# A change to a kernel

A Trainium2 kernel in Tile for eight cores. Each change is traced through the code before it is run; then its result is given, and at the end why.

## The inputs

From the reference program:

~~~python
kernel_name = 'mk_xattn_ffn_d1_seqx_r4_c6fb13'
~~~

The reference program's inputs, by name, type and shape, before any split over the cores:

~~~text
x: bfloat16 [4, 512, 256]
ctx_1024: bfloat16 [4, 1024, 256]
L0_xattn_Wq: bfloat16 [256, 256]
L0_xattn_bq: bfloat16 [256]
L0_xattn_Wo: bfloat16 [256, 256]
L0_xattn_bo: bfloat16 [256]
L0_ffn_wg1: bfloat16 [256, 64]
L0_ffn_bg1: bfloat16 [64]
L0_ffn_wg2: bfloat16 [64, 40]
L0_ffn_bg2: bfloat16 [40]
L0_ffn_We: bfloat16 [20, 256, 256]
L0_ffn_be: bfloat16 [20, 256]
~~~

## The kernel

This version passes the check below.

~~~python
from contextlib import ExitStack
import concourse.bass as bass
import concourse.tile as tile
from concourse import mybir
BF = mybir.dt.bfloat16
F32 = mybir.dt.float32
AF = mybir.ActivationFunctionType
OP = mybir.AluOpType
ET = mybir.EngineType
E = 20
def input_shard_spec():
    return {
        "x": (("core_a", "core_b"), None, None),
        "ctx_1024": (("core_a", "core_b"), None, None),
        "L0_xattn_Wq": ("hbm", None),
        "L0_xattn_bq": ("hbm",),
    }
def kernel(tc, ins, outs):
    nc = tc.nc
    ins = {k: v[tuple(slice(None) for _ in v.shape)] for k, v in ins.items()}
    x, ctx = ins["x"], ins["ctx_1024"]
    out = outs[0]
    with ExitStack() as es:
        cp = es.enter_context(tc.sbuf_pool(name="const", bufs=1))
        wp = es.enter_context(tc.sbuf_pool(name="work", bufs=2))
        pp = es.enter_context(tc.sbuf_pool(name="pexp", bufs=4))
        ps_o = es.enter_context(tc.psum_pool(name="ps_o", bufs=1))
        ps_t = es.enter_context(tc.psum_pool(name="ps_t", bufs=1))
        ps_e = es.enter_context(tc.psum_pool(name="ps_e", bufs=2))
        ps_s_stack = es.enter_context(ExitStack())
        ps_s = ps_s_stack.enter_context(tc.psum_pool(name="ps_s", bufs=2))
        es.enter_context(tc.manual_schedule(engines={ET.PE, ET.Activation, ET.DVE, ET.Pool, ET.SP}))
        V, A, P, T = nc.vector, nc.scalar, nc.gpsimd, nc.tensor
        x_sb = cp.tile([128, 4, 256], BF, name="x_sb")
        wq_sb = cp.tile([128, 256], BF, name="wq_sb")
        ctx_sb = cp.tile([128, 8, 256], BF, name="ctx_sb")
        cr = ctx[0].rearrange("(p n) d -> p n d", n=8)
        wo_sb = cp.tile([128, 2, 256], BF, name="wo_sb")
        xo_sb = cp.tile([128, 2, 256], BF, name="xo_sb")
        we_sb = cp.tile([128, E, 2, 256], BF, name="we_sb")
        wer = ins["L0_ffn_We"].rearrange("e (p k) o -> p e k o", k=2)
        bq_c = cp.tile([128, 1], BF, name="bq_c")
        bo_b = cp.tile([128, 256], BF, name="bo_b")
        wg1_sb = cp.tile([128, 2, 128], BF, name="wg1_sb")
        bg1_c = cp.tile([128, 1], BF, name="bg1_c")
        wg2_sb = cp.tile([128, E], BF, name="wg2_sb")
        bg2_b = cp.tile([128, E], BF, name="bg2_b")
        be_sb = cp.tile([128, 256], BF, name="be_sb")
        ident = cp.tile([128, 128], BF, name="ident")
        msk = cp.tile([128, 8], F32, name="msk")
        vt = cp.tile([128, 8, 8, 18], BF, name="vt")
        eps = cp.tile([128, 1], F32, name="eps")
        c128 = cp.tile([128, 128], BF, name="c128")
        gbp = [cp.tile([128, 128], BF, name=f"gbp{c}") for c in range(2)]
        xr = x[0].rearrange("(p n) d -> p n d", n=4)
        nc.sync.dma_start(out=x_sb[:, 0:2], in_=xr[:, 0:2])
        nc.scalar.dma_start(out=x_sb[:, 2:4], in_=xr[:, 2:4])
        nc.sync.dma_start(out=wq_sb[:], in_=ins["L0_xattn_Wq"])
        nc.scalar.dma_start(out=ctx_sb[:, 0:4], in_=cr[:, 0:4])
        nc.sync.dma_start(out=ctx_sb[:, 4:8], in_=cr[:, 4:8])
        A.preload_act_table_set("natural_log_exp_and_others")
        nc.sync.dma_start(out=bq_c[:], in_=ins["L0_xattn_bq"].unsqueeze(1))
        nc.sync.dma_start(out=wo_sb[:], in_=ins["L0_xattn_Wo"].rearrange("(n p) d -> p n d", p=128))
        warm = cp.tile([128, 512], BF, name="warm")
        V.memset(warm[:], 0.0)
        V.memset(eps[:], 1e-5)
        V.memset(c128[:], 1.0 / 128)
        P.memset(ident[:], 1.0)
        P.affine_select(out=ident[:], in_=ident[:], pattern=[[1, 128]], base=0, channel_multiplier=-1,
                        compare_op=OP.is_equal, fill=0.0)
        P.memset(msk[:], 1.0)
        P.affine_select(out=msk[:], in_=msk[:], pattern=[[-16, 8]], base=0,
                        channel_multiplier=1, compare_op=OP.is_ge, fill=0.0)
        P.affine_select(out=msk[:], in_=msk[:], pattern=[[16, 8]], base=15,
                        channel_multiplier=-1, compare_op=OP.is_ge, fill=0.0)
        P.memset(vt[:, :, :, 16:18], 1.0)
        hmask = cp.tile([128, 128], BF, name="hmask")
        P.tensor_copy(out=hmask[:].rearrange("p (h e) -> p h e", e=16), in_=msk[:].unsqueeze(2).broadcast_to([128, 8, 16]))
        mhalf = cp.tile([128, 1], F32, name="mhalf")
        P.memset(mhalf[:], -0.5)
        P.memset(wg1_sb[:], 0.0)
        P.memset(wg2_sb[:], 0.0)
        P.memset(be_sb[:], 0.0)
        P.memset(bg1_c[:], 0.0)
        for c in range(2):
            P.memset(gbp[c][:], 0.0)
        nc.sync.dma_start(out=bo_b[:], in_=ins["L0_xattn_bo"].unsqueeze(0).broadcast_to([128, 256]))
        pid = nc.sync.partition_id()
        nc.sync.dma_start(out=xo_sb[:],
                          in_=x[0].rearrange("(u c p) d -> p u c d", u=2, p=128)[:, bass.ds(pid % 2, 1)])
        nc.sync.dma_start(out=wg1_sb[:, :, 0:64], in_=ins["L0_ffn_wg1"].rearrange("(p k) h -> p k h", k=2))
        nc.sync.dma_start(out=bg1_c[0:64], in_=ins["L0_ffn_bg1"].unsqueeze(1))
        nc.sync.dma_start(out=wg2_sb[0:64], in_=ins["L0_ffn_wg2"][:, 0:E])
        nc.sync.dma_start(out=bg2_b[:], in_=ins["L0_ffn_bg2"][0:E].unsqueeze(0).broadcast_to([128, E]))
        nc.sync.dma_start(out=be_sb[0:E], in_=ins["L0_ffn_be"][:, :])
        for i in range(4):
            nc.sync.dma_start(out=we_sb[:, 5 * i:5 * i + 5], in_=wer[:, 5 * i:5 * i + 5])
        pwarm = [ps_s.tile([128, 512], F32, name="s") for _ in range(2)]
        for i in range(6):
            T.matmul(pwarm[i % 2][:], warm[:, 0:128], warm[:], start=True, stop=True)
        wqT = cp.tile([128, 2, 128], BF, name="wqT")
        ctxT = cp.tile([128, 2, 1024], BF, name="ctxT")
        kT = cp.tile([128, 1024], BF, name="kT")
        bq_f = cp.tile([128, 1], F32, name="bq_f")
        xn = cp.tile([128, 4, 256], BF, name="xn")
        xnT = [cp.tile([128, 2, 256], BF, name=f"xnT{a}") for a in range(2)]
        qT = cp.tile([128, 512], BF, name="qT")
        qp = cp.tile([128, 8, 512], BF, name="qp")
        st = wp.tile([128, 4, 6], F32, name="st")
        mv = wp.tile([128, 4, 2], F32, name="mv")
        lnv = wp.tile([128, 4], F32, name="lnv")
        r1 = wp.tile([128, 4], F32, name="r1")
        pcs = {}
        def ctx_tp(hf):
            pc = ps_e.tile([128, 2, 512], BF, name="pe")
            for n in range(4 * hf, 4 * hf + 4):
                for k in range(2):
                    T.transpose(pc[:, k, (n % 4) * 128:(n % 4 + 1) * 128], ctx_sb[:, n, k * 128:(k + 1) * 128],
                                ident[:])
            pcs[hf] = pc
        def ctx_ev(hf):
            if hf == 0:
                A.copy(out=ctxT[:, :, 0:512], in_=pcs[0][:])
            else:
                V.tensor_copy(out=ctxT[:, :, 512:1024], in_=pcs[1][:])
        def k_half(hf):
            pk = ps_o.tile([128, 512], F32, name="po")
            for k in range(2):
                T.matmul(pk[:], wqT[:, k], ctxT[:, k, hf * 512:(hf + 1) * 512], start=k == 0, stop=k == 1)
            dst = kT[:, hf * 512:(hf + 1) * 512]
            if hf == 0:
                A.activation(out=dst, in_=pk[:], func=AF.Identity, bias=bq_f[:])
            else:
                V.tensor_scalar(out=dst, in0=pk[:], scalar1=bq_f[:], scalar2=None, op0=OP.add)
        def v_half(hf):
            pv = ps_t.tile([128, 4, 128], BF, name="pt")
            for n in range(4):
                T.transpose(pv[:, n], kT[:, (4 * hf + n) * 128:(4 * hf + n + 1) * 128], ident[:])
            V.tensor_copy(out=vt[:, 4 * hf:4 * hf + 4, :, 0:16], in_=pv[:].rearrange("p n (h e) -> p n h e", e=16))
        pt = ps_t.tile([128, 2, 128], BF, name="pt")
        for k in range(2):
            T.transpose(pt[:, k], wq_sb[:, k * 128:(k + 1) * 128], ident[:])
        px = [ps_s.tile([128, 2, 256], BF, name="s") for _ in range(2)]
        for a in range(2):
            for n in (2 * a, 2 * a + 1):
                V.bn_stats(out=st[:, n], in_=x_sb[:, n])
            for n in (2 * a, 2 * a + 1):
                V.bn_aggr(out=mv[:, n], in_=st[:, n])
            if a == 1:
                A.copy(out=wqT[:], in_=pt[:])
            A.activation(out=lnv[:, 2 * a:2 * a + 2], in_=mv[:, 2 * a:2 * a + 2, 1], func=AF.Ln, bias=eps[:])
            A.activation(out=r1[:, 2 * a:2 * a + 2], in_=lnv[:, 2 * a:2 * a + 2], func=AF.Exp, scale=-0.5)
        def xn_tile(n):
            V.tensor_scalar(out=xn[:, n], in0=x_sb[:, n], scalar1=mv[:, n, 0:1], scalar2=r1[:, n:n + 1],
                            op0=OP.subtract, op1=OP.mult)
        def xn_t(n):
            for k in range(2):
                T.transpose(px[n // 2][:, k, (n % 2) * 128:(n % 2 + 1) * 128], xn[:, n, k * 128:(k + 1) * 128],
                            ident[:])
        for n in range(4):
            xn_tile(n)
        V.tensor_copy(out=bq_f[:], in_=bq_c[:])
        ctx_tp(0)
        ctx_ev(0)
        xn_t(0)
        xn_t(1)
        V.tensor_copy(out=xnT[0][:], in_=px[0][:])
        xn_t(2)
        xn_t(3)
        V.tensor_copy(out=xnT[1][:], in_=px[1][:])
        ctx_tp(1)
        pq = [ps_t.tile([128, 256], F32, name="pt"), ps_e.tile([128, 256], F32, name="pe")]
        for a in range(2):
            for k in range(2):
                T.matmul(pq[a][:], wqT[:, k], xnT[a][:, k], start=k == 0, stop=k == 1)
            if a == 0:
                k_half(0)
        for a in range(2):
            V.tensor_scalar(out=qp[:, 0, 256 * a:256 * a + 256], in0=pq[a][:], scalar1=bq_f[:], scalar2=msk[:, 0:1],
                            op0=OP.add, op1=OP.mult)
        stiles, ptiles, potiles = {}, {}, {}
        def S(u):
            h, kp = divmod(u, 4)
            s = ps_s.tile([128, 2, 512], F32, name="s")
            for g in range(2):
                kc = 2 * kp + g
                T.matmul(s[:, g], kT[:, kc * 128:(kc + 1) * 128], qp[:, h], start=True, stop=True)
            stiles[u] = s
        def EXP(u):
            p = pp.tile([128, 2, 512], BF, name="p")
            A.activation(out=p[:], in_=stiles.pop(u)[:], func=AF.Exp, scale=0.25)
            ptiles[u] = p
        def AV(u):
            h, kp = divmod(u, 4)
            if kp == 0:
                potiles[h] = ps_o.tile([128, 4, 17], F32, name="po")
            po, p = potiles[h], ptiles.pop(u)
            for g in range(2):
                for n in range(4):
                    T.matmul(po[:, n], p[:, g, n * 128:(n + 1) * 128], vt[:, 2 * kp + g, h, 0:17],
                             start=(kp == 0 and g == 0 and n == 0), stop=(kp == 3 and g == 1 and n == 3),
                             skip_group_check=True)
        att2 = cp.tile([128, 2, 9, 4, 16], BF, name="att")
        att = att2[:, 0]
        P.memset(att2[:, :, 8], 0.0)
        P.memset(att2[:, 1, 0:8], 0.0)
        sel = {}
        attT = [cp.tile([128, 2, 128], BF, name=f"attT{c}") for c in range(2)]
        def norm(h):
            po = potiles.pop(h)
            rz = wp.tile([128, 4], F32, name="rz")
            V.reciprocal(out=rz[:], in_=po[:, :, 16])
            V.tensor_tensor(out=att[:, h], in0=po[:, :, 0:16],
                            in1=rz[:].unsqueeze(2).broadcast_to([128, 4, 16]), op=OP.mult)
        def att_t(h, nh):
            pt = ps_t.tile([128, 128], BF, name="pt")
            src = att2[:].rearrange("p s h n d -> p (s h n d)")[:, bass.ds(sel["pe"] * 576 + 64 * h, 128)]
            T.transpose(pt[:], src, ident[:])
            for hh in range(nh):
                for jj in range(2):
                    src = pt[64 * hh:64 * hh + 64].rearrange("p (r a b) -> p b a r", a=2, b=2)[:, jj]
                    hl = (h + hh) % 4
                    V.tensor_copy(out=attT[h // 4][64 * jj:64 * jj + 64, :, 32 * hl:32 * hl + 32], in_=src)
        woT = cp.tile([128, 2, 256], BF, name="woT")
        bg1_f = cp.tile([128, 1], F32, name="bg1_f")
        y_bf = [cp.tile([128, 256], BF, name=f"y{c}") for c in range(2)]
        R = [dict(), dict()]
        def wo_t():
            pt = ps_t.tile([128, 2, 256], BF, name="pt")
            for a in range(2):
                for n in range(2):
                    T.transpose(pt[:, a, n * 128:(n + 1) * 128], wo_sb[:, n, 128 * a:128 * a + 128], ident[:])
            V.tensor_copy(out=woT[:], in_=pt[:])
        def late_consts():
            V.tensor_copy(out=bg1_f[:], in_=bg1_c[:])
        def pw_pre(c, pool, name):
            pw = pool.tile([128, 256], F32, name=name)
            T.matmul(pw[:], ident[:], xo_sb[:, c], start=True, stop=False, skip_group_check=True)
            T.matmul(pw[:], c128[:], bo_b[:], start=False, stop=False, skip_group_check=True)
            R[c]["pw"] = pw
        def wo(c):
            for a in range(2):
                T.matmul(R[c]["pw"][:], attT[c][:, a], woT[:, a], start=False, stop=a == 1, skip_group_check=True)
        def ln_stats(c):
            pw = R[c]["pw"]
            st2 = wp.tile([128, 6], F32, name="st2")
            mv2 = wp.tile([128, 2], F32, name="mv2")
            V.bn_stats(out=st2[:], in_=pw[:])
            V.bn_aggr(out=mv2[:], in_=st2[:])
            r2 = wp.tile([128, 1], F32, name="r2")
            if c == 0:
                ve = wp.tile([128, 1], F32, name="ve")
                V.tensor_scalar(out=ve[:], in0=mv2[:, 1:2], scalar1=1e-5, scalar2=None, op0=OP.add)
                P.tensor_tensor(out=r2[:], in0=ve[:], in1=mhalf[:], op=OP.pow)
            else:
                lv2 = wp.tile([128, 1], F32, name="lv2")
                A.activation(out=lv2[:], in_=mv2[:, 1:2], func=AF.Ln, bias=eps[:])
                A.activation(out=r2[:], in_=lv2[:], func=AF.Exp, scale=-0.5)
            R[c].update(mv=mv2, r2=r2)
        def ln_apply(c):
            xf = wp.tile([128, 256], BF, name="xf")
            V.tensor_scalar(out=xf[:], in0=R[c]["pw"][:], scalar1=R[c]["mv"][:, 0:1], scalar2=R[c]["r2"][:],
                            op0=OP.subtract, op1=OP.mult)
            R[c]["xf"] = xf
        def x1_copy(c):
            x1 = cp.tile([128, 256], F32, name=f"x1{c}")
            if c == 0:
                V.tensor_copy(out=x1[:], in_=R[c]["pw"][:])
            else:
                A.copy(out=x1[:], in_=R[c]["pw"][:])
            R[c]["x1"] = x1
        def xf_t(c):
            pt = ps_t.tile([128, 2, 128], BF, name="pt")
            xfr = R[c]["xf"][:].rearrange("p (a k) -> p k a", k=2)
            for k in range(2):
                T.transpose(pt[:, k], xfr[:, k], ident[:])
            xfT = cp.tile([128, 2, 128], BF, name=f"xfT{c}")
            V.tensor_copy(out=xfT[:], in_=pt[:])
            R[c]["xfT"] = xfT
        def h_mm(c):
            ph = ps_t.tile([128, 128], F32, name="pt")
            for k in range(2):
                T.matmul(ph[:], wg1_sb[:, k], R[c]["xfT"][:, k], start=k == 0, stop=k == 1)
            R[c]["ph"] = ph
        def gelu(c):
            gT = wp.tile([128, 128], BF, name="gT")
            A.activation(out=gT[:], in_=R[c]["ph"][:], func=AF.Gelu, bias=bg1_f[:])
            R[c]["gT"] = gT
        def logits(c):
            pl = ps_t.tile([128, E], F32, name="pt")
            T.matmul(pl[:], c128[:], bg2_b[:], start=True, stop=False)
            T.matmul(pl[:], R[c]["gT"][:], wg2_sb[:], start=False, stop=True)
            m8 = wp.tile([128, 8], F32, name="m8")
            V.max(out=m8[:], in_=pl[:])
            nm_ = wp.tile([128, 1], F32, name="nm")
            V.tensor_scalar(out=nm_[:], in0=m8[:, 0:1], scalar1=(-1.0 if c == 0 else -0.5), scalar2=None, op0=OP.mult)
            mk = wp.tile([128, E], F32, name="mk")
            V.tensor_scalar(out=mk[:], in0=pl[:], scalar1=m8[:, 1:2], scalar2=None, op0=OP.is_ge)
            R[c].update(pl=pl, m8=m8, nm=nm_, mk=mk)
        def sm_exp(c):
            ex = wp.tile([128, E], F32, name="ex")
            es_ = wp.tile([128, 1], F32, name="es")
            A.activation(out=ex[:], in_=R[c]["pl"][:], func=AF.Exp, bias=R[c]["nm"][:], accum_out=es_[:])
            R[c].update(ex=ex, es=es_)
        def sm_tanh(c):
            tn = wp.tile([128, E], F32, name="tn")
            A.activation(out=tn[:], in_=R[c]["pl"][:], func=AF.Tanh, scale=0.5, bias=R[c]["nm"][:])
            om = wp.tile([128, E], F32, name="om")
            V.tensor_scalar(out=om[:], in0=tn[:], scalar1=-1.0, scalar2=1.0, op0=OP.mult, op1=OP.add)
            V.reciprocal(out=om[:], in_=om[:])
            ex = wp.tile([128, E], F32, name="ex")
            es_ = wp.tile([128, 1], F32, name="es")
            V.scalar_tensor_tensor(out=ex[:], in0=tn[:], scalar=1.0, in1=om[:], op0=OP.add, op1=OP.mult,
                                   accum_out=es_[:])
            R[c].update(ex=ex, es=es_)
        def gates(c):
            r = R[c]
            rs = wp.tile([128, 1], F32, name="rs")
            V.reciprocal(out=rs[:], in_=r["es"][:])
            gt = wp.tile([128, E], F32, name="gt")
            V.scalar_tensor_tensor(out=gt[:], in0=r["ex"][:], scalar=rs[:], in1=r["mk"][:], op0=OP.mult, op1=OP.mult)
            r.update(gt=gt)
        def gb_copy(c):
            V.tensor_copy(out=gbp[c][:, 0:E], in_=R[c]["gt"][:])
        def gb_t(c):
            pt = ps_t.tile([128, 128], BF, name="pt")
            T.transpose(pt[:], gbp[c][:], ident[:])
            gbT = wp.tile([128, 128], BF, name="gbT")
            if c == 0:
                V.tensor_copy(out=gbT[:], in_=pt[:])
            R[c].update(gbT=gbT, gpt=pt)
        U = [cp.tile([128, E, 256], BF, name=f"U{c}") for c in range(2)]
        acc = [cp.tile([128, 256], F32, name=f"acc{i}") for i in range(3)]
        py = {}
        def ex_mm(c, e2, pool, nm):
            pe = pool.tile([128, 512], F32, name=nm)
            for k in range(2):
                T.matmul(pe[:], R[c]["xfT"][:, k], we_sb[:, 2 * e2:2 * e2 + 2, k], start=k == 0, stop=k == 1)
            return pe
        def ev_plain(c, e2, pe, eng):
            dst = U[c][:, 2 * e2:2 * e2 + 2].rearrange("p e o -> p (e o)")
            if eng is A:
                A.copy(out=dst, in_=pe[:])
            else:
                V.tensor_copy(out=dst, in_=pe[:])
        def ev_gated(c, e2, pe):
            for j in range(2):
                e = 2 * e2 + j
                A.activation(out=U[c][:, e], in_=pe[:, 256 * j:256 * j + 256], func=AF.Copy,
                             scale=R[c]["gt"][:, e:e + 1])
        def stt(c, e, src, dst, add):
            V.scalar_tensor_tensor(out=dst, in0=src, scalar=R[c]["gt"][:, e:e + 1], in1=add, op0=OP.mult, op1=OP.add)
        def add_in(c, es_, lhs):
            for e in es_:
                T.matmul(py[c][:], lhs(e), U[c][:, e], start=False, stop=False, skip_group_check=True)
        def be_in(c):
            t = ps_o.tile([128, 256], F32, name="po")
            T.matmul(t[:], R[c]["gbT"][:], be_sb[:], start=True, stop=False, skip_group_check=True)
            py[c] = t
        first = [True]
        def sttA(src, e):
            stt(0, e, src, acc[0][:], R[0]["x1"][:] if first[0] else acc[0][:])
            first[0] = False
        def exA_evac(e2):
            ev_plain(0, e2, ex_mm(0, e2, ps_e, "pe"), V)
        def exA_UV(e2):
            for j in range(2):
                sttA(U[0][:, 2 * e2 + j], 2 * e2 + j)
        accp = cp.tile([128, 256], F32, name="accp")
        tmpp = cp.tile([128, 256], F32, name="tmpp")
        def exA_U1(e):
            P.tensor_scalar(out=accp[:] if e == 0 else tmpp[:], in0=U[0][:, e], scalar1=R[0]["gt"][:, e:e + 1],
                            scalar2=None, op0=OP.mult)
            if e:
                P.tensor_tensor(out=accp[:], in0=accp[:], in1=tmpp[:], op=OP.add)
        def exA_U(e2):
            for j in range(2):
                exA_U1(2 * e2 + j)
        def exA_gated(e2):
            pe = ex_mm(0, e2, ps_e, "pe")
            for j in range(2):
                sttA(pe[:, 256 * j:256 * j + 256], 2 * e2 + j)
        def qp_mask(h):
            V.tensor_scalar(out=qp[:, h], in0=qT[:], scalar1=msk[:, h:h + 1], scalar2=None, op0=OP.mult)
        sq = cp.tile([128, 3, 512], BF, name="sq")
        nrm = cp.tile([128, 3], F32, name="nrm")
        flag = cp.tile([128, 1], mybir.dt.int32, name="flag")
        def g_sq(i):
            src = qT[:] if i == 0 else kT[:, 512 * i - 512:512 * i]
            V.tensor_scalar(out=sq[:, i], in0=src, scalar1=1e9, scalar2=-1e9, op0=OP.min, op1=OP.max)
            V.tensor_tensor(out=sq[:, i], in0=sq[:, i], in1=sq[:, i], op=OP.mult)
        def g_mm(i):
            ps = ps_e.tile([128, 512], F32, name="pe")
            T.matmul(ps[:], hmask[:], sq[:, i], start=True, stop=True)
            V.reduce_max(out=nrm[:, i:i + 1], in_=ps[:], axis=mybir.AxisListType.X)
        def g_flag():
            k2 = wp.tile([128, 1], F32, name="k2")
            V.tensor_tensor(out=k2[:], in0=nrm[:, 1:2], in1=nrm[:, 2:3], op=OP.max)
            b1 = wp.tile([128, 1], F32, name="b1")
            V.tensor_tensor(out=b1[:], in0=nrm[:, 0:1], in1=k2[:], op=OP.mult)
            V.tensor_scalar(out=b1[:], in0=b1[:], scalar1=65536.0, scalar2=None, op0=OP.is_gt)
            bad = cp.tile([128, 1], BF, name="bad")
            V.scalar_tensor_tensor(out=bad[:], in0=k2[:], scalar=1e8, in1=b1[:], op0=OP.is_gt, op1=OP.max)
            R[0]["bad"] = bad
        def g_flag2():
            ps = ps_t.tile([128, 1], F32, name="pt")
            T.matmul(ps[:], c128[:], R[0]["bad"][:], start=True, stop=True)
            V.tensor_scalar(out=flag[:], in0=ps[:], scalar1=0.0, scalar2=None, op0=OP.is_gt)
        def guard():
            fl = nc.values_load(flag[0:1, 0:1], min_val=0, max_val=1,
                                skip_runtime_bounds_check_because="the flag is a comparison result, 0 or 1")
            sel["pe"] = fl
            with tc.If(fl != 0, preferred_fallthrough_block=False):
                for h in range(4, 8):
                    qp_mask(h)
                with tc.For_i(0, 32, 1) as i:
                    mx = wp.tile([128, 2], F32, name="mx")
                    sc = [ps_e.tile([128, 512], F32, name="pe") for _ in range(2)]
                    for a in range(2):
                        T.matmul(sc[a][:], qp[:].rearrange("p h q -> p (h q)")[:, bass.ds(i * 128, 128)],
                                 kT[:, 512 * a:512 * a + 512], start=True, stop=True)
                        V.reduce_max(out=mx[:, a:a + 1], in_=sc[a][:], axis=mybir.AxisListType.X)
                    nmx = wp.tile([128, 1], F32, name="nmx")
                    V.tensor_tensor(out=nmx[:], in0=mx[:, 0:1], in1=mx[:, 1:2], op=OP.max)
                    V.tensor_scalar(out=nmx[:], in0=nmx[:], scalar1=-0.25, scalar2=None, op0=OP.mult)
                    ep = wp.tile([128, 8, 128], BF, name="ep")
                    for a in range(2):
                        A.activation(out=ep[:, 4 * a:4 * a + 4].rearrange("p c k -> p (c k)"), in_=sc[a][:],
                                     func=AF.Exp, scale=0.25, bias=nmx[:])
                    pt = ps_t.tile([128, 8, 128], BF, name="pt")
                    for kc in range(8):
                        T.transpose(pt[:, kc], ep[:, kc], ident[:])
                    eT = wp.tile([128, 8, 128], BF, name="eT")
                    V.tensor_copy(out=eT[:], in_=pt[:])
                    vh = wp.tile([128, 8, 17], BF, name="vh")
                    V.tensor_copy(out=vh[:], in_=vt[:].rearrange("p c h e -> p c (h e)")[:, :, bass.ds((i // 4) * 18, 17)])
                    o = ps_e.tile([128, 17], F32, name="pe")
                    for kc in range(8):
                        T.matmul(o[:], eT[:, kc], vh[:, kc], start=kc == 0, stop=kc == 7)
                    rz = wp.tile([128, 1], F32, name="rzs")
                    V.reciprocal(out=rz[:], in_=o[:, 16:17])
                    V.tensor_scalar(out=att2[:].rearrange("p s h n d -> p (s h n d)")[:, bass.ds(i * 16 + 576, 16)],
                                    in0=o[:, 0:16], scalar1=rz[:], scalar2=None, op0=OP.mult)
        fill = {u: [] for u in range(32)}
        pre = {u: [] for u in range(32)}
        def at(u, f, *a):
            fill[u].append(lambda: f(*a))
        for h, u in ((2, 4), (3, 8), (4, 11), (5, 12), (6, 13), (7, 14)):
            at(u, qp_mask, h)
        for i in range(3):
            at(i + 1, g_sq, i)
            at(i + 3, g_mm, i)
        at(6, g_flag)
        at(7, wo_t)
        at(8, g_flag2)
        at(9, late_consts)
        at(10, guard)
        at(12, att_t, 0, 2)
        at(15, pw_pre, 0, ps_e, "pe")
        at(16, att_t, 2, 2)
        at(17, wo, 0)
        at(17, ln_stats, 0)
        at(17, ln_apply, 0)
        at(18, x1_copy, 0)
        at(20, xf_t, 0)
        at(21, h_mm, 0)
        at(22, lambda: A.preload_act_table_set("gelu_and_others"))
        at(22, gelu, 0)
        at(22, lambda: A.preload_act_table_set("natural_log_exp_and_others"))
        at(22, exA_evac, 0)
        at(22, exA_evac, 1)
        at(22, logits, 0)
        at(22, exA_evac, 2)
        at(22, exA_evac, 3)
        at(24, sm_exp, 0)
        at(24, gates, 0)
        at(24, gb_copy, 0)
        at(24, exA_U, 0)
        at(24, exA_gated, 4)
        at(25, att_t, 4, 2)
        at(26, exA_gated, 5)
        at(26, exA_U, 1)
        at(28, exA_U, 2)
        at(28, exA_U1, 7)
        at(30, gb_t, 0)
        at(29, att_t, 6, 1)
        at(29, lambda: sttA(U[0][:, 6], 6))
        ctx_ev(1)
        S(0)
        for a in range(2):
            V.tensor_scalar(out=qT[:, 256 * a:256 * a + 256], in0=pq[a][:], scalar1=bq_f[:], scalar2=None, op0=OP.add)
            if a == 0:
                k_half(1)
                S(1)
                v_half(0)
        fill[0].append(lambda: v_half(1))
        fill[0].append(lambda: qp_mask(1))
        for u in range(32):
            EXP(u)
            for f in pre[u]:
                f()
            if u + 2 < 32:
                S(u + 2)
            AV(u)
            if u % 4 == 3:
                norm(u // 4)
            for f in fill[u]:
                f()
        ps_s_stack.close()
        ps_w = es.enter_context(tc.psum_pool(name="ps_w", bufs=1, reuse_waits="tile"))
        ps_x = es.enter_context(tc.psum_pool(name="ps_x", bufs=3, reuse_waits="tile"))
        p7 = ex_mm(0, 7, ps_x, "px")
        ev_gated(0, 7, p7)
        att_t(7, 1)
        pw_pre(1, ps_w, "pw")
        p8 = ex_mm(0, 8, ps_x, "px")
        ev_gated(0, 8, p8)
        wo(1)
        p6 = ex_mm(0, 6, ps_x, "px")
        p9 = ex_mm(0, 9, ps_e, "pe")
        ln_stats(1)
        A.preload_act_table_set("gelu_and_others")
        sttA(p6[:, 0:256], 12)
        ln_apply(1)
        sttA(p9[:, 256:512], 19)
        be_in(0)
        add_in(0, range(14, 18), lambda e: ident[:])
        for i in range(3):
            T.matmul(p8[:, 0:256], warm[:, 0:128], warm[:, 0:256], start=True, stop=True)
        xf_t(1)
        h_mm(1)
        sttA(p9[:, 0:256], 18)
        sttA(p6[:, 256:512], 13)
        P.tensor_tensor(out=acc[2][:], in0=acc[0][:], in1=accp[:], op=OP.add)
        B = {}
        def mmB(e2, pool, name):
            B[e2] = ex_mm(1, e2, pool, name)
        def D_build(es_):
            for e in es_:
                V.tensor_scalar(out=D[:, e], in0=ident[:], scalar1=R[1]["gt"][:, e:e + 1], scalar2=None, op0=OP.mult)
        def add_D(es_):
            add_in(1, es_, lambda e: D[:, e])
        def add_I(es_):
            add_in(1, es_, lambda e: ident[:])
        fB = [True, True]
        def sttB(e2):
            for j in range(2):
                e = 2 * e2 + j
                src = B[e2][:, 256 * j:256 * j + 256]
                if j == 1 and fB[1]:
                    V.tensor_scalar(out=accB[1][:], in0=src, scalar1=R[1]["gt"][:, e:e + 1], scalar2=None, op0=OP.mult)
                else:
                    stt(1, e, src, accB[j][:], R[1]["x1"][:] if fB[j] else accB[j][:])
                fB[j] = False
        D = cp.tile([128, 8, 128], BF, name="D")
        accB = [cp.tile([128, 256], F32, name=f"accB{i}") for i in range(3)]
        gelu(1)
        mmB(0, ps_e, "pe")
        ev_plain(1, 0, B[0], A)
        logits(1)
        mmB(1, ps_e, "pe")
        mmB(2, ps_x, "px")
        V.tensor_tensor(out=y_bf[0][:], in0=acc[2][:], in1=py[0][:], op=OP.add)
        sm_tanh(1)
        ev_plain(1, 1, B[1], A)
        mmB(3, ps_x, "px")
        ev_plain(1, 2, B[2], A)
        x1_copy(1)
        mmB(4, ps_x, "px")
        gates(1)
        gb_copy(1)
        ev_plain(1, 3, B[3], A)
        mmB(5, ps_e, "pe")
        gb_t(1)
        ev_gated(1, 4, B[4])
        mmB(6, ps_e, "pe")
        D_build(range(0, 4))
        V.tensor_copy(out=R[1]["gbT"][:], in_=R[1]["gpt"][:])
        D_build(range(4, 8))
        mmB(7, ps_x, "px")
        ev_gated(1, 6, B[6])
        mmB(8, ps_w, "pw")
        mmB(9, ps_x, "px")
        sttB(5)
        ev_gated(1, 8, B[8])
        be_in(1)
        add_D(range(0, 8))
        add_I((8, 9))
        sttB(7)
        sttB(9)
        add_I((12, 13, 16, 17))
        V.tensor_tensor(out=accB[2][:], in0=accB[0][:], in1=accB[1][:], op=OP.add)
        V.tensor_tensor(out=y_bf[1][:], in0=accB[2][:], in1=py[1][:], op=OP.add)
        ev = cp.tile([128, 2, 8, 256], BF, name="ev")
        ov = out[:, :, :].rearrange("b s d -> (b s) d").rearrange("(r n p) d -> p n r d", r=8, p=128)
        with tc.collective(replica_groups=[list(range(8))], shared_outs=[ev[:]], sems=2) as cc:
            for c in range(2):
                cc.remote_dma_broadcast_einops(ev[:, c], y_bf[c][:], remote_sem=cc.sems[c], repeat="R p f -> S p R f")
            for c in range(2):
                cc.wait_inc(cc.sems[c], 16, acquire=[ev[:, c]])
                nc.sync.dma_start(out=ov[:, c], in_=ev[:, c])
~~~

## The check

Each version is built for the chip and then run in the instruction-level simulator with its race detector on. The run must end, and the outputs must be finite and agree with the reference within bounds. A version can fail by a data race, a semaphore race, a deadlock, NaN or inf, wrong values, a read of memory that it has not written, or a refusal by the build. The simulator fills memory that was never written with NaN and refuses most reads of bytes that still belong to an earlier tile. Tile gives a tile its slot at its first write; tiles of one tag take their slots in the order in which the code first writes them, while other ready work may be reordered; a deadlock over slots is found when the kernel is built. The race detector takes semaphore waits and drains, with what follows from them, as order. Queue order serves between TensorE's matmuls and transposes, except in the row-tile case below; on another engine it does not order a compute instruction's write after an earlier compute instruction's read, whatever the distance. It also counts as data races, when nothing orders them, two engines on one PSUM bank and 32-partition quadrant, reads included; two matmuls from different row tiles of one tiling mode into one bank and quadrant; and two Pool instructions in which different Q7 cores both read or both write the same 16 partitions, the cores being counted from each operand's start partition. A wait on an engine's compute instruction covers its earlier compute instructions. Most reads of SBUF or PSUM bytes last written under another tensor's name are refused, padding included.

## Change 1, to the kernel above

~~~diff
--- before.py
+++ after.py
@@ -231,6 +231,46 @@
                 for n in range(2):
                     T.transpose(pt[:, a, n * 128:(n + 1) * 128], wo_sb[:, n, 128 * a:128 * a + 128], ident[:])
             V.tensor_copy(out=woT[:], in_=pt[:])
+        woTc = cp.tile([128, 2, 256], BF, name="woTc")
+        xoc = cp.tile([128, 256], BF, name="xoc")
+        boc = cp.tile([128, 256], BF, name="boc")
+        stc = cp.tile([128, 4, 6], F32, name="stc")
+        mvc = cp.tile([128, 4, 2], F32, name="mvc")
+        def center(i):
+            src = (woT[:, 0], woT[:, 1], xo_sb[:, 1], bo_b[:])[i]
+            dst = (woTc[:, 0], woTc[:, 1], xoc[:], boc[:])[i]
+            V.bn_stats(out=stc[:, i], in_=src)
+            V.bn_aggr(out=mvc[:, i], in_=stc[:, i])
+            P.tensor_scalar(out=dst, in0=src, scalar1=mvc[:, i, 0:1], scalar2=None, op0=OP.subtract)
+        def pc_mm(lhs, rhs, first=False):
+            for k in range(2):
+                T.matmul(R[1]["pc"][:, k], lhs.rearrange("p (m k) -> p k m", k=2)[:, k], rhs,
+                         start=first and k == 0, stop=False, skip_group_check=True)
+        def pc_pre():
+            R[1]["pc"] = ps_o.tile([128, 2, 128], F32, name="po")
+            pc_mm(xoc[:], ident[:], True)
+            pc_mm(boc[:], c128[:])
+        def pc_wo():
+            for a in range(2):
+                pc_mm(woTc[:, a], attT[1][:, a])
+            xcT = cp.tile([128, 2, 128], BF, name="xfT1")
+            A.copy(out=xcT[:], in_=R[1]["pc"][:])
+            R[1]["xfT"] = xcT
+        def g_mm1():
+            pg = ps_t.tile([128, 64], F32, name="pt")
+            for k in range(2):
+                T.matmul(pg[:], R[1]["xfT"][:, k], wg1_sb[:, k, 0:64], start=k == 0, stop=k == 1)
+            G = wp.tile([128, 64], BF, name="G")
+            A.copy(out=G[:], in_=pg[:])
+            R[1]["G"] = G
+        def dr_build():
+            Dr = wp.tile([128, 128], BF, name="Dr")
+            V.tensor_scalar(out=Dr[:], in0=ident[:], scalar1=R[1]["r2"][:], scalar2=None, op0=OP.mult)
+            R[1]["Dr"] = Dr
+        def h_mm1():
+            ph = ps_t.tile([64, 128], F32, name="pt")
+            T.matmul(ph[:], R[1]["G"][:], R[1]["Dr"][:], start=True, stop=True)
+            R[1]["ph"] = ph
         def late_consts():
             V.tensor_copy(out=bg1_f[:], in_=bg1_c[:])
         def pw_pre(c, pool, name):
@@ -248,14 +288,7 @@
             V.bn_stats(out=st2[:], in_=pw[:])
             V.bn_aggr(out=mv2[:], in_=st2[:])
             r2 = wp.tile([128, 1], F32, name="r2")
-            if c == 0:
-                ve = wp.tile([128, 1], F32, name="ve")
-                V.tensor_scalar(out=ve[:], in0=mv2[:, 1:2], scalar1=1e-5, scalar2=None, op0=OP.add)
-                P.tensor_tensor(out=r2[:], in0=ve[:], in1=mhalf[:], op=OP.pow)
-            else:
-                lv2 = wp.tile([128, 1], F32, name="lv2")
-                A.activation(out=lv2[:], in_=mv2[:, 1:2], func=AF.Ln, bias=eps[:])
-                A.activation(out=r2[:], in_=lv2[:], func=AF.Exp, scale=-0.5)
+            P.tensor_scalar(out=r2[:], in0=mv2[:, 1:2], scalar1=1e-5, scalar2=-0.5, op0=OP.add, op1=OP.pow)
             R[c].update(mv=mv2, r2=r2)
         def ln_apply(c):
             xf = wp.tile([128, 256], BF, name="xf")
@@ -284,12 +317,13 @@
             R[c]["ph"] = ph
         def gelu(c):
             gT = wp.tile([128, 128], BF, name="gT")
-            A.activation(out=gT[:], in_=R[c]["ph"][:], func=AF.Gelu, bias=bg1_f[:])
+            n = 128 if c == 0 else 64
+            A.activation(out=gT[0:n], in_=R[c]["ph"][:], func=AF.Gelu, bias=bg1_f[0:n])
             R[c]["gT"] = gT
         def logits(c):
             pl = ps_t.tile([128, E], F32, name="pt")
             T.matmul(pl[:], c128[:], bg2_b[:], start=True, stop=False)
-            T.matmul(pl[:], R[c]["gT"][:], wg2_sb[:], start=False, stop=True)
+            T.matmul(pl[:], R[c]["gT"][0:64], wg2_sb[0:64], start=False, stop=True)
             m8 = wp.tile([128, 8], F32, name="m8")
             V.max(out=m8[:], in_=pl[:])
             nm_ = wp.tile([128, 1], F32, name="nm")
@@ -322,6 +356,17 @@
             r.update(gt=gt)
         def gb_copy(c):
             V.tensor_copy(out=gbp[c][:, 0:E], in_=R[c]["gt"][:])
+        def gates1():
+            r = R[1]
+            rs = wp.tile([128, 1], F32, name="rs")
+            V.reciprocal(out=rs[:], in_=r["es"][:])
+            rr = wp.tile([128, 1], F32, name="rr")
+            V.tensor_scalar(out=rr[:], in0=rs[:], scalar1=r["r2"][:], scalar2=None, op0=OP.mult)
+            V.scalar_tensor_tensor(out=gbp[1][:, 0:E], in0=r["ex"][:], scalar=rs[:], in1=r["mk"][:], op0=OP.mult,
+                                   op1=OP.mult)
+            gt = wp.tile([128, E], F32, name="gt")
+            V.scalar_tensor_tensor(out=gt[:], in0=r["ex"][:], scalar=rr[:], in1=r["mk"][:], op0=OP.mult, op1=OP.mult)
+            r.update(gt=gt)
         def gb_t(c):
             pt = ps_t.tile([128, 128], BF, name="pt")
             T.transpose(pt[:], gbp[c][:], ident[:])
@@ -369,8 +414,8 @@
         accp = cp.tile([128, 256], F32, name="accp")
         tmpp = cp.tile([128, 256], F32, name="tmpp")
         def exA_U1(e):
-            P.tensor_scalar(out=accp[:] if e == 0 else tmpp[:], in0=U[0][:, e], scalar1=R[0]["gt"][:, e:e + 1],
-                            scalar2=None, op0=OP.mult)
+            P.tensor_tensor(out=accp[:] if e == 0 else tmpp[:], in0=U[0][:, e],
+                            in1=R[0]["gt"][:, e:e + 1].broadcast_to([128, 256]), op=OP.mult)
             if e:
                 P.tensor_tensor(out=accp[:], in0=accp[:], in1=tmpp[:], op=OP.add)
         def exA_U(e2):
@@ -456,6 +501,10 @@
         at(9, late_consts)
         at(10, guard)
         at(12, att_t, 0, 2)
+        at(13, center, 0)
+        at(13, center, 1)
+        at(14, center, 2)
+        at(14, center, 3)
         at(15, pw_pre, 0, ps_e, "pe")
         at(16, att_t, 2, 2)
         at(17, wo, 0)
@@ -481,7 +530,7 @@
         at(26, exA_gated, 5)
         at(26, exA_U, 1)
         at(28, exA_U, 2)
-        at(28, exA_U1, 7)
+        at(30, lambda: R[0].update(p7=ex_mm(0, 7, ps_e, "pe")))
         at(30, gb_t, 0)
         at(29, att_t, 6, 1)
         at(29, lambda: sttA(U[0][:, 6], 6))
@@ -509,29 +558,27 @@
         ps_s_stack.close()
         ps_w = es.enter_context(tc.psum_pool(name="ps_w", bufs=1, reuse_waits="tile"))
         ps_x = es.enter_context(tc.psum_pool(name="ps_x", bufs=3, reuse_waits="tile"))
-        p7 = ex_mm(0, 7, ps_x, "px")
-        ev_gated(0, 7, p7)
+        ev_gated(0, 7, R[0]["p7"])
+        A.preload_act_table_set("gelu_and_others")
+        p8 = ex_mm(0, 8, ps_x, "px")
+        pw_pre(1, ps_w, "pw")
         att_t(7, 1)
-        pw_pre(1, ps_w, "pw")
-        p8 = ex_mm(0, 8, ps_x, "px")
+        pc_pre()
+        wo(1)
+        ln_stats(1)
+        pc_wo()
+        exA_U1(7)
+        p6 = ex_mm(0, 6, ps_x, "px")
+        g_mm1()
         ev_gated(0, 8, p8)
-        wo(1)
-        p6 = ex_mm(0, 6, ps_x, "px")
-        p9 = ex_mm(0, 9, ps_e, "pe")
-        ln_stats(1)
-        A.preload_act_table_set("gelu_and_others")
+        p9 = ex_mm(0, 9, ps_x, "px")
         sttA(p6[:, 0:256], 12)
-        ln_apply(1)
+        dr_build()
+        be_in(0)
+        add_in(0, range(14, 16), lambda e: ident[:])
+        h_mm1()
+        sttA(p6[:, 256:512], 13)
         sttA(p9[:, 256:512], 19)
-        be_in(0)
-        add_in(0, range(14, 18), lambda e: ident[:])
-        for i in range(3):
-            T.matmul(p8[:, 0:256], warm[:, 0:128], warm[:, 0:256], start=True, stop=True)
-        xf_t(1)
-        h_mm(1)
-        sttA(p9[:, 0:256], 18)
-        sttA(p6[:, 256:512], 13)
-        P.tensor_tensor(out=acc[2][:], in0=acc[0][:], in1=accp[:], op=OP.add)
         B = {}
         def mmB(e2, pool, name):
             B[e2] = ex_mm(1, e2, pool, name)
@@ -556,39 +603,40 @@
         accB = [cp.tile([128, 256], F32, name=f"accB{i}") for i in range(3)]
         gelu(1)
         mmB(0, ps_e, "pe")
+        logits(1)
+        add_in(0, range(16, 18), lambda e: ident[:])
+        sttA(p9[:, 0:256], 18)
+        P.tensor_tensor(out=acc[2][:], in0=acc[0][:], in1=accp[:], op=OP.add)
+        sm_tanh(1)
         ev_plain(1, 0, B[0], A)
-        logits(1)
         mmB(1, ps_e, "pe")
+        ev_plain(1, 1, B[1], A)
         mmB(2, ps_x, "px")
+        x1_copy(1)
+        ev_plain(1, 2, B[2], A)
+        mmB(3, ps_x, "px")
+        mmB(4, ps_x, "px")
+        gates1()
+        ev_gated(1, 3, B[3])
+        gb_t(1)
+        mmB(5, ps_e, "pe")
+        ev_gated(1, 4, B[4])
+        D_build(range(0, 2))
+        V.tensor_copy(out=R[1]["gbT"][:], in_=R[1]["gpt"][:])
         V.tensor_tensor(out=y_bf[0][:], in0=acc[2][:], in1=py[0][:], op=OP.add)
-        sm_tanh(1)
-        ev_plain(1, 1, B[1], A)
-        mmB(3, ps_x, "px")
-        ev_plain(1, 2, B[2], A)
-        x1_copy(1)
-        mmB(4, ps_x, "px")
-        gates(1)
-        gb_copy(1)
-        ev_plain(1, 3, B[3], A)
-        mmB(5, ps_e, "pe")
-        gb_t(1)
-        ev_gated(1, 4, B[4])
         mmB(6, ps_e, "pe")
-        D_build(range(0, 4))
-        V.tensor_copy(out=R[1]["gbT"][:], in_=R[1]["gpt"][:])
-        D_build(range(4, 8))
+        D_build(range(2, 6))
+        sttB(5)
         mmB(7, ps_x, "px")
-        ev_gated(1, 6, B[6])
+        sttB(6)
         mmB(8, ps_w, "pw")
         mmB(9, ps_x, "px")
-        sttB(5)
-        ev_gated(1, 8, B[8])
+        sttB(7)
+        sttB(8)
+        ev_gated(1, 9, B[9])
         be_in(1)
-        add_D(range(0, 8))
-        add_I((8, 9))
-        sttB(7)
-        sttB(9)
-        add_I((12, 13, 16, 17))
+        add_D(range(0, 6))
+        add_I((6, 7, 8, 9, 18, 19))
         V.tensor_tensor(out=accB[2][:], in0=accB[0][:], in1=accB[1][:], op=OP.add)
         V.tensor_tensor(out=y_bf[1][:], in0=accB[2][:], in1=py[1][:], op=OP.add)
         ev = cp.tile([128, 2, 8, 256], BF, name="ev")
~~~

### Trace

1. Hunks, in order.
 - New SBUF `woTc`, `xoc`, `boc`, `stc`, `mvc`, and new functions `center`, `pc_mm`, `pc_pre`, `pc_wo`, `g_mm1`, `dr_build`, `h_mm1`. They use tags `po` and `pt`, and work tags `G` and `Dr`.
 - `ln_stats` becomes one Pool `tensor_scalar` (add, pow) for both halves.
 - `gelu` covers 64 rows for c=1; `logits` contracts over 64 rows for both halves.
 - `gates1` writes `gbp[1]` and a gate scaled by `r2`.
 - `exA_U1` multiplies through a broadcast `tensor_tensor`.
 - Fill: `center` at 13 and 14; `exA_U1(7)` moves to the tail; p7 goes to tag `pe` at 30.
 - Tail: reordered, with p9 in `px`, a different split of experts, and `ln_apply(1)`, `xf_t(1)`, `h_mm(1)` removed.

2. `center`. Are the sources written first? `woT` is written by `wo_t` at u=7, and `xo_sb` and `bo_b` by DMAs at the top. `center` runs at u=13 and 14. Rows are 256 wide, and `bn_stats` writes the six values of `stc[:, i]`. Pool reads only SBUF here: bf16 rows and an fp32 [128,1] scalar. The four `stc` and `mvc` columns are distinct. Growth is about 2.2 KiB per partition plus two small work tags, so no space sum is needed.

3. Algebra of `pc`. `pc[m,k,q]` starts as the sum over p of `xoc[p,2m+k]*ident[p,q]`, which is `xoc[q,2m+k]`. The bias term is `boc/128` summed over 128 equal rows. The last term is the sum of `woTc[p,a,2m+k]*attT[1][p,a,q]`. Removing each row's mean over d removes the mean of the sum, so `pc` is the centred, transposed residual row. Layout [m,k,q] with d=2m+k matches `xf_t`'s `(a k)` with k=2, and `we_sb` and `wg1_sb` with `(p k)`. The missing `r2` must come back later (step 6).

4. Accumulation bits of `pc`. Size is 2*128*4 = 1024 bytes, one bank. Only `first and k == 0` starts. The Trainium skill's PSUM page says a first matmul clears the bits of the whole bank over the written quadrants, and later matmuls overwrite where a bit is clear. So k=1 overwrites its columns, and the `boc` and `woTc` matmuls add. Could k=1's columns have been started a second time? `pc_mm(boc[:], c128[:])` leaves `first` False, so no. `stop` never comes, as with `py`, under `skip_group_check=True`; on the chip the stop flag has no effect by the same page.

5. Gate path. `pg` [128,64] is `xcT` by `wg1[:, k, 0:64]`; `G` is its copy. `ph[j,q]` is the sum over p of `G[p,j]*Dr[p,q]`, so `G[q,j]*r2[q]`. `ph` has 64 partitions; `gelu` writes `gT[0:64]` with `bias=bg1_f[0:64]`. Rows 64 to 127 of that `gT` are unwritten. Does anything read them? `logits` takes `gT[0:64]` and `wg2_sb[0:64]`, so that question is answered. For c=0 the dropped rows met zero rows of `wg2_sb`, so the sum is unchanged.

6. Scaling. Expert products use unscaled `xcT`, so every gate on them must carry `r2`. `gates1` builds `rr = rs*r2` and `gt = ex*rr*mk`; `D_build`, `sttB` and `ev_gated` all use `gt`. The bias gate in `gbp[1]` uses plain `rs`, correct for `be`. The residual `x1` still comes from `pw`. The extra rounding of `G` and of `r2` in `Dr` is of bf16 size; a near tie in the top two could flip, the same kind of noise bf16 already gives. The check's bounds are not printed.

7. Row tiles in `logits`. A K=128 matmul is followed by a K=64 one into the same bank. Do they run as different row tiles of one tiling mode? One spans all 128 rows and the other rows 0 to 63; they share rows and differ in mode. The Trainium skill's TensorE page says matmuls start and end in program order, so the second adds after the first. M=128 in both, so all quadrants are covered.

8. `ln_stats` as `op0=OP.add, op1=OP.pow` on Pool: `mv2` and `r2` are SBUF fp32. For c == 0 the old code ran add on Vector and pow on Pool by `tensor_tensor`. The variance plus 1e-5 is positive, so pow gives no NaN. `mhalf` is left unread, harmless. Legality of a Pool pow with an immediate is not shown by a printed line; it is the same ALU operation already executed there.

9. Activation tables. The gelu set is now loaded after the last loop `EXP`. Later Scalar work is Copy, Gelu and Tanh; the c=1 Ln and Exp are gone. No switch back is needed.

10. Slots of `pe` (2). At u=30 p7 follows `exA_gated(5)`, whose readers are at u=26. p7's readers are the first tail line. Then B0, B1, B5, B6: B0 and B1 are read by `ev_plain` before `mmB(5)`, and B5, B6 are read by `sttB`. No tile is used after its successor's first write.

11. Slots of `px` (3): p8, p6, p9, B2, B3, B4, B7, B9. p8 is read by `ev_gated(0, 8, p8)` before p9 is even written. p6's sttA 12 and 13, and p9's 19 and 18, precede `mmB(2)`. B2 is read before `mmB(7)`, B3 by `ev_gated(1, 3, B[3])` before `mmB(9)`. `pw` goes to B8 only after `x1_copy(1)`.

12. Slots of `po` and `pt` (1 each). `po`: head 7 (read by `norm(7)`), `pc` (read by the `xcT` copy), py[0] (read by the `y_bf[0]` add), then `be_in(1)`. `pt`: att_t(7), `pg`, `ph` until `gelu(1)`, `pl` until `sm_tanh(1)`, then `gb_t(1)`. Each last read stands before the next first write. Dependencies all run forward in the written order, so engines issuing in that order form no cycle.

13. Experts, c=0: Pool 0-5 and 7; sttA 6, 8-13, 18, 19; matmul 14-17. All twenty, once each. `accp` ends with `exA_U1(7)` before the `acc[2]` add, and `acc[0]` with sttA 18 before it. c=1: D 0-5; gated 6-9, 18, 19; `sttB` 10-17. All twenty. `D_build` covers 0-1 and 2-5, matching `add_D(range(0, 6))`. The first `sttB(5)` seeds from `x1`, set by `x1_copy(1)` earlier.

14. `exA_U1`: Pool multiplies bf16 `U[0]` by a step-0 fp32 broadcast in SBUF, both starting at partition 0, output fp32. Producers are `exA_evac` and `gates(0)`. The cross-engine waits are those Tile generates from these accesses.

15. Weighing. No fault was followed to a failure. The riskiest new access is `R[1]["pc"]` in the single `po` slot; its last reader `A.copy(out=xcT[:], in_=R[1]["pc"][:])` precedes `be_in(0)`. Residual doubts are the K=64 accumulation, the Pool pow form and the added bf16 rounding. The forecast is that the version passes.

Verdict before the run: it passes the check (chance of passing: 82 in 100).

### Result

The version was refused by the build.

~~~text
AssertionError: tensor_scalar on nc.gpsimd: op0=add and op1=pow must each be one of bypass, add, subtract, mult, max, min, is_equal, is_gt, is_ge, is_le, is_lt, the Pool engine's TENSOR_SCALAR op set (neuron-cc: NCC_IXCG966 "Instruction engine check failed (Pool)"; a bit-vector op pair is a Vector-engine-only form there, NCC_IBIR766). not_equal and the bit-vector ops run on nc.vector.tensor_scalar; divide, pow, mod and abs_max on neither engine's tensor_scalar
~~~

## Trying a fix

The message refuses a `tensor_scalar` on `nc.gpsimd` with `op0=add` and `op1=pow`, because `pow` is outside the Pool set it lists. It adds that neither engine's `tensor_scalar` takes `pow`. The only such line is the new `r2` line in `ln_stats`, which replaced both branches there. Step 8 took the earlier pow as precedent, but that one was a `tensor_tensor` with `mhalf`. A repair has to supply (variance + 1e-5)^-0.5 in allowed forms. Moving the line to Vector would be refused too, and Ln with Exp would need the table set that the change no longer loads in the tail. So both halves take the former c=0 pair: a Vector add into `ve`, then a Pool `tensor_tensor` pow with `mhalf`. The other Pool `tensor_scalar`, in `center`, uses only `subtract`, which is listed.

~~~diff
--- before.py
+++ after.py
@@ -289,5 +289,7 @@
             V.bn_aggr(out=mv2[:], in_=st2[:])
             r2 = wp.tile([128, 1], F32, name="r2")
-            P.tensor_scalar(out=r2[:], in0=mv2[:, 1:2], scalar1=1e-5, scalar2=-0.5, op0=OP.add, op1=OP.pow)
+            ve = wp.tile([128, 1], F32, name="ve")
+            V.tensor_scalar(out=ve[:], in0=mv2[:, 1:2], scalar1=1e-5, scalar2=None, op0=OP.add)
+            P.tensor_tensor(out=r2[:], in0=ve[:], in1=mhalf[:], op=OP.pow)
             R[c].update(mv=mv2, r2=r2)
         def ln_apply(c):
~~~

Both instructions ran in the passing kernel with the same shapes, so the refused form is gone. The tag `ve` has two slots and two tiles, each read once by the pow just after its write, and its space was already held before the change. In the tail the pow precedes `exA_U1(7)` and `dr_build`, so order stays forward. The remaining risk is a fault hidden by the build stop, such as the mixed-dtype broadcast in `exA_U1` or the added rounding. Chance of passing: 85 in 100.

The patched version passed the check.

The run confirms that the refusal is gone and that the check finds no second fault behind it; it was not run on a chip. The patch cures the fault for the check. It gives up the single-instruction form for a Vector add and a Pool power. The refused line already depended on Vector through `mv2`; Pool's dependence on Vector now runs through `ve`. The add could stay on Pool, untested. "no longer loads in the tail" is false: the tail never loaded the Ln and Exp set; the change moves the gelu load before `ln_stats(1)`.

## Why change 1 failed

Which ALU ops an instruction accepts is set per instruction form and engine, not per ALU operation. The rule comes from the build's message. What protected these lines before the change was the choice of form: for c == 0 the exponent stood in the tile `mhalf` and the power was a Pool `tensor_tensor`, and c == 1 took Ln and Exp on the Scalar engine. No data, slot or schedule is involved.

On a chip. The build refuses this version, so no program exists and nothing reaches a chip.

The trace in hindsight. Step 8 visited the right line and closed it wrongly. It said "Legality of a Pool pow with an immediate is not shown by a printed line; it is the same ALU operation already executed there." The doubt was sound, the reason given against it was not. The printed lines gave a warning: the removed code kept a whole tile `mhalf` of -0.5 for the power, and no `tensor_scalar` in the passing kernel uses pow. They suggest the restriction without stating it. Calling the unread `mhalf` "harmless" passed over the same clue.

Step 2 counts two small work tags; `gates1` adds a third, `rr`, which plays no part in the refusal. The deciding counts of steps 10 and 13 hold. Step 15 kept the Pool pow form only as a residual doubt, called `R[1]["pc"]` the riskiest new access, and forecast a pass; the forecast was false. Its other two doubts, the K=64 accumulation and the added bf16 rounding, did not fail the patched version, which keeps both.

To carry over. When a change moves an ALU op to another instruction form or engine, check the op against the set that the new form allows on that engine; pow accepted in a Pool `tensor_tensor` does not make it legal in `tensor_scalar`.
